# A change to a kernel

A Trainium2 kernel in raw Bass. Each change is traced through the code before it is run; then its result is given, and at the end why.

## The inputs

From the reference program:

~~~python
kernel_name = 'mk_gnn_ffn_d2_gnn_r32_c02d28'
~~~

The reference program's inputs, by name, type and shape:

~~~text
x: float32 [3125, 256]
src: int32 [50000]
dst: int32 [50000]
edge_attr_64: float32 [50000, 64]
L0_gnn_w1: float32 [256, 128]
L0_gnn_b1: float32 [128]
L0_gnn_w2: float32 [128, 256]
L0_gnn_b2: float32 [256]
L0_gnn_gcn_w: float32 [256, 1]
L0_gnn_gcn_b: float32 [1]
L0_ffn_W_gat: float32 [256, 16]
L0_ffn_att_src: float32 [4, 4]
L0_ffn_att_dst: float32 [4, 4]
L0_ffn_b_gat: float32 [16]
L0_ffn_ln_gamma: float32 [16]
L0_ffn_ln_beta: float32 [16]
L0_ffn_W1: float32 [4, 256, 512]
L0_ffn_b1: float32 [4, 512]
L0_ffn_W2: float32 [4, 512, 256]
L0_ffn_b2: float32 [4, 256]
L0_ffn_edge_index: int32 [2, 32768]
L1_gnn_W: float32 [256, 256]
L1_gnn_A: float32 [1, 576]
L1_ffn_gamma: float32 [256]
L1_ffn_beta: float32 [256]
L1_ffn_Wr: float32 [256, 8]
L1_ffn_br: float32 [8]
L1_ffn_W1: float32 [8, 256, 512]
L1_ffn_b1: float32 [8, 512]
L1_ffn_W2: float32 [8, 512, 256]
L1_ffn_b2: float32 [8, 256]
~~~

## The kernel

This version passes the check below. Parts that the changes do not touch are left out, as marked.

~~~python
from contextlib import ExitStack
import concourse.bass as bass
from concourse import mybir
F32 = mybir.dt.float32
BF16 = mybir.dt.bfloat16
I32 = mybir.dt.int32
ALU = mybir.AluOpType
ACT = mybir.ActivationFunctionType
AX_X = mybir.AxisListType.X
N = 3125
P = 125
J = N // P
D = 256
# ... lines 14 to 18 left out
HEADS = 4
HX = HEADS * NE0
HF = HX + HEADS
HW = HF + HEADS
HALF = 16
# ... lines 24 to 36 left out
SW = 10
# ... lines 38 to 44 left out
PART = 4
# ... lines 46 to 60 left out
YS = 4
ZS = 4
ROWS_I = 4096
SPLIT = 112
PARTS = (slice(0, SPLIT), slice(SPLIT, P))
ROUND = 12582912.0
EPS = 1e-5
BN = 6
NODE_GROUPS = tuple((j, min(j + 4, J)) for j in range(0, J, 4))
class Link:
    def __init__(self, eng, sem):
        self.eng, self.sem, self.n = eng, sem, 0
# ... lines 73 to 83 left out
class Memory:
    def __init__(self, nc, ctx, prefix=""):
        self.nc, self.ctx, self.prefix, self.sems = nc, ctx, prefix, []
        ctx.callback(self.clear)
    def clear(self):
        if self.sems:
            self.nc.clear_and_free_semaphores(self.sems)
            self.nc.all_engine_barrier()
    def sb(self, name, shape, dt=F32):
        return self.ctx.enter_context(self.nc.sbuf_tensor(self.prefix + name, shape, dt))
    def ps(self, name, shape, dt=F32):
        return self.ctx.enter_context(self.nc.psum_tensor(self.prefix + name, shape, dt))
    def sem(self, name):
        self.sems.append(self.nc.alloc_semaphore(self.prefix + name))
        return self.sems[-1]
# ... lines 99 to 113 left out
class NodeNorm:
# ... lines 115 to 124 left out
    def begin(self, v, link, x, g):
        j0, j1 = NODE_GROUPS[g]
        for j in range(j0, j1):
            v.bn_stats(self.st[:, j, :], x[:, j, :]).then_inc(link.sem, 1)
        link.loop_end(j1 - j0)
        v.wait_ge(link.sem, link.n)
        for j in range(j0, j1):
            v.bn_aggr(self.mv[:, j, :], self.st[:, j, :]).then_inc(link.sem, 1)
        link.loop_end(j1 - j0)
        v.wait_ge(link.sem, link.n)
        v.tensor_scalar(self.var[:, j0:j1], self.mv[:, j0:j1, 1], self.scale, self.bias, ALU.mult, ALU.add).then_inc(self.var_ready, 1)
    def root(self, act, g):
        j0, j1 = NODE_GROUPS[g]
        act.wait_ge(self.var_ready, g + 1)
        act.activation(self.std[:, j0:j1], self.var[:, j0:j1], ACT.Sqrt).then_inc(self.std_ready, 1)
    def turn_over(self, v, link, g):
        j0, j1 = NODE_GROUPS[g]
# ... lines 142 to 145 left out
    def apply(self, act, xl, x, g):
        j0, j1 = NODE_GROUPS[g]
        act.wait_ge(self.rstd_ready, g + 1)
        for j in range(j0, j1):
            act.activation(xl[:, j, :], x[:, j, :], ACT.Identity, bias=self.shift[:, j:j + 1],
                           scale=self.rstd[:, j:j + 1]).then_inc(self.xl_ready, 1)
    def end(self, v, link, xl, x, g, ready=None):
        j0, j1 = NODE_GROUPS[g]
        v.wait_ge(self.std_ready, g + 1)
        link(v.reciprocal(self.rstd[:, j0:j1], self.std[:, j0:j1]))
        for j in range(j0, j1):
            v.tensor_scalar(xl[:, j, :], x[:, j, :], self.mv[:, j, 0:1], self.rstd[:, j:j + 1],
                            ALU.subtract, ALU.mult).then_inc(ready or self.xl_ready, 1)
def turn_group(pe, c, ps, xl_ready, ps_free, turned, g, others=0):
    j0, j1 = NODE_GROUPS[g]
    pe.wait_ge(xl_ready, j1 - others)
    for k in range(K):
        if g:
            pe.wait_ge(ps_free, (g - 1) * K + k + 1)
        for j in range(j0, j1):
            ins = pe.transpose(ps[k][:, (j - j0) * P:(j - j0 + 1) * P], c.xl[:, j, k * 128:(k + 1) * 128], c.ident[0:P, 0:P])
        ins.then_inc(turned, 1)
def keep_warm(pe, c, ps, count):
    for _ in range(count):
        pe.matmul(ps[:], c.zeros_b[:], c.zeros_b[:].unsqueeze(1).broadcast_to([128, 4, 128]), start=True, stop=True)
def copy_group(act, c, ps, ps_free, turned, g, scaled=None):
    j0, j1 = NODE_GROUPS[g]
    for k in range(K):
        act.wait_ge(turned, g * K + k + 1)
        to, of = c.xt[:, k, j0 * P:j1 * P], ps[k][:, 0:(j1 - j0) * P]
        if scaled is None:
            ins = act.copy(to, of)
        else:
            ins = act.activation(to, of, ACT.Identity, bias=scaled[:, 1, k:k + 1], scale=scaled[:, 0, k:k + 1])
# ... lines 180 to 186 left out
def constants(nc, c, io):
    with ExitStack() as ctx:
        m = Memory(nc, ctx, "constants_")
# ... lines 190 to 194 left out
        with nc.Block() as block:
            @block.sync
            def _(sp):
# ... lines 198 to 204 left out
                sp.dma_start(c.last_rows[last:LP].rearrange("p k q -> p (k q)")[:, 0:rest],
                             io["dst"][last * 4 * QW:E1].unsqueeze(0)).then_inc(c.last_in, 16)
                for part in PARTS:
                    sp.dma_start(c.x[part], io["x"].rearrange("(p j) d -> p j d", j=J)[part]).then_inc(c.x_in, 16)
            @block.gpsimd
            def _(pool):
# ... lines 211 to 215 left out
            def _(v):
                link = Link(v, chain)
                v.wait_ge(iotas, 2)
                link(v.tensor_copy(c.row[:], row_i[:]))
                link(v.tensor_copy(c.col[:], col_i[:]))
                link(v.tensor_copy(c.row_b[:], c.row[:, 0:128]))
# ... lines 222 to 228 stand in the diff
        self.src_i = m.sb("ids_src_i", [Q2, T2], I32)
        self.dst_hi = m.sb("ids_dst_hi", [Q2, T2])
        self.dst_lo = m.sb("ids_dst_lo", [Q2, T2], BF16)
# ... lines 232 to 244 left out
    def tensor(self, pe, c, banks):
        pe.wait_ge(self.rows_ready, 1)
        for rows, bank in zip((self.rows_f[:, 0, :, :], self.rows_hi, self.rows_lo), banks):
            for b in range(C2):
                ins = pe.transpose(bank[:, b * R2:(b + 1) * R2], rows[:, b, :], c.ident[:])
        ins.then_inc(self.turned, 1)
    def split(self, v, link):
        v.wait_ge(self.ids_in, 32)
        link(v.tensor_copy(self.rows_f[:], self.rows_i[:]))
        link(v.tensor_scalar(self.rows_hi[:], self.rows_f[:, 1, :, :], -float(J // 2), 1.0 / J, ALU.add, ALU.mult))
        link(v.tensor_scalar(self.rows_hi[:], self.rows_hi[:], ROUND, -ROUND, ALU.add, ALU.add))
        v.scalar_tensor_tensor(self.rows_lo[:], self.rows_hi[:], -float(J), self.rows_f[:, 1, :, :], ALU.mult, ALU.add).then_inc(self.rows_ready, 1)
        v.tensor_copy(self.rows_hi_b[:], self.rows_hi[:]).then_inc(self.hi_ready, 1)
    def keep(self, v, banks):
        v.wait_ge(self.turned, 1)
        for to, bank in zip((self.src_i, self.dst_hi, self.dst_lo), banks):
            v.tensor_copy(to[:], bank[:, 0:T2])
def block_gcn(nc, c, io, keep, of_weights):
    with ExitStack() as ctx:
        m = Memory(nc, keep, "gcn_")
        local = Memory(nc, ctx, "gcn_")
# ... lines 266 to 308 left out
        mean = m.sb("mean", [128, K])
        hidden = m.sb("hidden", [128, 1])
        hidden_row = m.sb("hidden_row", [128, P])
        gate1 = m.sb("gate1", [P, D])
        val, val_rest = tab.edge, per_item
        zeros = gate1[0:1, :]
        last_i = m.sb("last_i", [1, 2, EP - E1], I32)
        looked = [local.ps(f"looked{i}", [128, 512]) for i in range(4)]
        parts = [local.ps(f"parts{i}", [128, 512]) for i in range(3)]
        ps_gate = local.ps("ps_gate", [128, 512])
        ps_h, ps_turn, ps_warm = looked[0:2], looked[2:4], ps_gate
# ... lines 320 to 335 left out
        hot_ready, counted, per_item_ready, item_rows_turned, item_rows_ready, nodes_summed = (
            m.sem(n) for n in ("hot_ready", "counted", "per_item_ready", "item_rows_turned", "item_rows_ready", "nodes_summed"))
        hot_t_ready, looked_up, looked_free = m.sem("hot_t_ready"), m.sem("looked_up"), m.sem("looked_free")
        val_ready, added, hd_ready = m.sem("val_ready"), m.sem("added"), m.sem("hd_ready")
        spa_in, spa_ready, xl_ready = m.sem("spa_in"), m.sem("spa_ready"), m.sem("xl_ready")
        zeroed, table_out = m.sem("zeroed"), m.sem("table_out")
        chain = m.sem("gcn_chain")
        span = lambda i: slice(i * GI, (i + 1) * GI)
        with ExitStack() as edges:
            e = Memory(nc, edges, "gcn_")
            hot = e.sb("hot", [QW, IG, 128], BF16)
            hi_lines = [e.sb(f"hi_line{i}", [128, GI * QW], BF16) for i in range(2)]
            with ExitStack() as products:
                f = Memory(nc, products, "gcn_")
# ... lines 350 to 352 left out
            with ExitStack() as early:
                f = Memory(nc, early, "gcn_")
# ... lines 355 to 362 left out
            with ExitStack() as doubled:
                f = Memory(nc, doubled, "gcn_")
                dst2 = f.sb("dst2", [QW, IG, 2], BF16)
                lo2 = f.sb("lo2", [QW, IG, 2], BF16)
# ... lines 367 to 373 stand in the diff
        norm = NodeNorm(local)
        xl = local.sb("xl", [P, J, D])
        c.xt = local.sb("xt", [128, K, N])
        grown = local.sb("grown", [P, 2, 4, D])
        groups = len(NODE_GROUPS)
        early = groups - 2
        with nc.Block() as block:
            @block.sync
            def _(sp):
                sp.dma_start(gcn_w[:], io["L0_gnn_gcn_w"].rearrange("d o -> o d").broadcast_to([P, D])).then_inc(gcn_in, 16)
                sp.dma_start(gcn_b[:], io["L0_gnn_gcn_b"].unsqueeze(0).broadcast_to([P, 1])).then_inc(gcn_in, 16)
                sp.dma_start(w1[:], io["L0_gnn_w1"].rearrange("(k p) r -> p k r", p=128)).then_inc(gate_in, 16)
                sp.dma_start(w2[:], io["L0_gnn_w2"]).then_inc(gate_in, 16)
                sp.dma_start(b1[:], io["L0_gnn_b1"].unsqueeze(1)).then_inc(gate_in, 16)
                sp.dma_start(b2[:], io["L0_gnn_b2"].unsqueeze(0)).then_inc(gate_in, 16)
                sp.dma_start(w_gat[:, :, 0:HX], io["L0_ffn_W_gat"].rearrange("(k p) r -> p k r", p=128)).then_inc(w_in, 16)
                for i, name in enumerate(("L0_ffn_att_src", "L0_ffn_att_dst")):
                    sp.dma_start(att[:, i, :], io[name].rearrange("h e -> (h e)").unsqueeze(0).broadcast_to([128, HX])).then_inc(w_in, 16)
# ... lines 392 to 399 left out
                for i in range(BI):
# ... lines 401 to 404 left out
                    sp.dma_start(hi_lines[i % 3][:], lines[i:i + 1, :].broadcast_to([128, GI * QW])).then_inc(line_in[i % 3], 16)
                sp.wait_ge(w_out, 16)
                sp.dma_start(tab.w_line[0:1, :], c.w_dram.unsqueeze(0)).then_inc(w_line_in, 16)
# ... lines 408 to 415 left out
            def _(pool):
                pool.memset(zeros, 0.0).then_inc(zeroed, 1)
                pool.memset(last_i[:, 0, :], 0).then_inc(zeroed, 1)
                pool.memset(last_i[:, 1, :], N).then_inc(zeroed, 1)
                pool.wait_ge(zeroed, 3)
                pool.dma_start(c.src_pad[E1:EP].unsqueeze(0), last_i[:, 0, :]).then_inc(table_out, 16)
                pool.dma_start(c.dst_pad[E1:EP].unsqueeze(0), last_i[:, 1, :]).then_inc(table_out, 16)
                pool.dma_start(c.x_rows[0:1, :], zeros).then_inc(table_out, 16)
                pool.wait_ge(table_out, 48)
                pool.wait_ge(c.padded, 32)
                pool.wait_ge(items_ready, 1)
                table = lambda ap: ap.rearrange("(t q) -> t q", q=QW)
                for i, (of, done) in enumerate(((c.dst_pad, dst_in), (c.src_pad, src_in))):
                    for k in range(I4):
                        at = bass.IndirectOffsetOnAxis(ap=tab.item_t_i[:, k:k + 1], axis=0)
                        pool.indirect_dma_start(rows_i[:, i, k, :], None, table(of), at).then_inc(done, 16)
# ... lines 432 to 435 left out
            def _(act):
# ... lines 437 to 446 left out
                act.wait_ge(mean_turned, 1)
                act.copy(mean[:], ps_gate[:, D:D + K]).then_inc(mean_ready, 1)
                act.wait_ge(var_ready, 2)
                act.activation(std[:, 1, :], deg[:], ACT.Sqrt).then_inc(std_ready, 1)
                act.wait_ge(table_out, 48)
                act.wait_ge(gate_sum, 1)
                act.activation(gate1[:], ps_gate[0:P, 0:D], ACT.Sigmoid).then_inc(gate_ready, 1)
                act.wait_ge(added, 1)
                def normed(j0, j1):
                    for j in range(j0, min(j1, J)):
                        act.activation(xl[:, j, :], c.x[:, j, :], ACT.Identity, bias=shift[:, j:j + 1],
# ... lines 458 to 461 left out
                for g in range(groups + 2):
                    normed(AHEAD + 4 * g, AHEAD + 4 * g + 4)
                    if g < groups:
                        norm.root(act, g)
                    if 1 <= g <= early:
                        norm.apply(act, c.xl, c.x, g - 1)
# ... lines 468 to 470 left out
            def _(pe):
# ... lines 472 to 480 left out
                for rows, bank in ((src_rows, parts[1]), (src_lo, parts[2])):
                    for k in range(I4):
                        ins = pe.transpose(bank[:, k * 128:(k + 1) * 128], rows[:, k, :], c.ident[:])
# ... lines 484 to 514 left out
                def look(i):
# ... lines 516 to 518 left out
                    for g in range(GI):
                        for part in range(3):
                            ins = pe.matmul(looked[i % 4][:, g * J:(g + 1) * J], hi_hot_t[:, i % 2, g * QW:(g + 1) * QW],
                                            hd_b[:, part, :], start=(part == 0), stop=(part == 2))
# ... lines 523 to 542 left out
                keep_warm(pe, c, ps_warm, 12)
                def product(g):
                    pe.wait_ge(turn_free, (g + 1) * K)
                    for j in range(*NODE_GROUPS[g]):
                        to = ps_h[j // HALF][:, (j % HALF) * HW:(j % HALF + 1) * HW]
                        for k in range(K):
                            ins = pe.matmul(to[0:P], c.xt[:, k, j * P:(j + 1) * P], w_gat[:, k, :], start=(k == 0), stop=(k == K - 1))
                    ins.then_inc(h_summed, 1)
                for g in range(groups):
                    if g < early:
                        turn_group(pe, c, ps_turn, norm.xl_ready, turn_free, turned, g)
                    else:
                        turn_group(pe, c, ps_turn, norm.late_ready, turn_free, turned, g, NODE_GROUPS[early][0])
                    keep_warm(pe, c, ps_warm, 3)
                    if g:
                        product(g - 1)
                product(groups - 1)
            @block.vector
            def _(v):
# ... lines 562 to 565 left out
                link(v.tensor_scalar(fifth, c.row[:, 0:P], -(P // J // 2), J / P, ALU.add, ALU.mult))
# ... lines 567 to 602 left out
                v.scalar_tensor_tensor(src_lo[:], src_hi[:], -float(J), src_rows[:], ALU.mult, ALU.add).then_inc(src_ready, 1)
# ... lines 604 to 653 left out
                v.tensor_copy(hidden_row[:], hidden[:, 0:1].broadcast_to([128, P])).then_inc(hidden_ready, 1)
# ... lines 655 to 721 left out
                v.wait_ge(h_summed, groups)
# ... lines 723 to 759 left out
def block_gat_edges(nc, c, io):
    with ExitStack() as ctx:
# ... lines 762 to 772 left out
        found = m.sb("found", [Q2, 2, G2, HEADS, J])
# ... lines 774 to 787 left out
        beside = m.ps("beside", [Q2, 512])
        rows = [turned[s][:, 0:G2 * HF].rearrange("q (g f) -> q g f", f=HF) for s in range(2)]
# ... lines 790 to 796 left out
        gathered = [m.sem(f"ge_gathered{i}") for i in range(S2)]
        some = lambda i, n: bass.ds(i, n) if not isinstance(i, int) else slice(i, i + n)
        with nc.Block() as block:
            @block.sync
            def _(sp):
                lines = c.hi_line_dram2.rearrange("(b e) -> b e", e=G2 * Q2)
                for s in range(2):
                    sp.dma_start(hi_line[:, s, :], lines[s:s + 1, :].broadcast_to([P, G2 * Q2])).then_inc(line_in[s], 16)
                for i, name in enumerate(("L0_ffn_b_gat", "L0_ffn_ln_gamma", "L0_ffn_ln_beta")):
                    sp.dma_start(params[:, i, :], io[name].unsqueeze(0).broadcast_to([P, HX])).then_inc(s_["par_in"], 16)
                def load(b, s):
                    sp.wait_ge(s_["hot_t_ready"], b * 2 + (s - 1))
                    sp.dma_start(hi_line[:, s, :], lines[bass.ds(b * 2 + s, 1), :].broadcast_to([P, G2 * Q2])).then_inc(line_in[s], 16)
# ... lines 810 to 818 left out
            def _(pool):
                for i in range(B2):
# ... lines 821 to 823 left out
                    for u in range(G2):
                        at = bass.IndirectOffsetOnAxis(ap=src_i[:, i * G2 + u:i * G2 + u + 1], axis=0)
                        pool.indirect_dma_start(ring[:, slot, u, :], None, c.h_table, at).then_inc(gathered[slot], 16)
            @block.scalar
            def _(act):
                act.wait_ge(s_["self_in"], 1)
                act.activation(own_rows[:, :, HX:HF], own[:, 1, :, :], ACT.Exp).then_inc(s_["self_done"], 1)
                with act.Fori(0, B2 // 2) as b:
                    for s in range(2):
                        act.wait_ge(s_["exp_ready"], b * 2 + (s + 1))
                        act.activation(rows[s][:, :, HX:HF], below[:, s, :, :], ACT.Exp).then_inc(s_["exp_done"], 1)
# ... lines 835 to 839 left out
            def _(pe):
# ... lines 841 to 867 left out
            def _(v):
# ... lines 869 to 894 left out
                def find(i, s, slot):
# ... lines 896 to 903 left out
                    v.tensor_reduce(a_dst_e[:, s, :, :], found[:, s, :, :, :], AX_X, ALU.add).then_inc(s_["found_done"], 1)
                def logits(i, s, slot, seen):
                    v.wait_ge(s_["found_done"], i + 1)
                    v.tensor_tensor(logit[:, s, 1, :, :], a_dst_e[:, s, :, :], spread(c.most[:], 1, [Q2, G2, HEADS]), ALU.add)
                    v.wait_ge(gathered[slot], seen)
# ... lines 909 to 917 left out
                def scale_rows(i, s, slot):
                    v.wait_ge(s_["exp_done"], i + 1)
                    v.tensor_tensor(rows[s][:, :, 0:HX].rearrange("q t (h e) -> q t h e", e=NE0), ring[:, slot, :, 0:HX].rearrange("q t (h e) -> q t h e", e=NE0),
                                    spread(rows[s][:, :, HX:HF], 3, [Q2, G2, HEADS, NE0]), ALU.mult).then_inc(s_["ring_free"], 1)
                def lay_out(i, s, slot, g0=0, g1=G2):
                    v.wait_ge(s_["ring_free"], i + 1)
                    v.tensor_tensor(payload[:, s, g0:g1, :].rearrange("q g (j f) -> q g j f", f=HF),
                                    spread(lo_hot[:, slot, g0:g1, :], 3, [Q2, g1 - g0, J, HF]),
                                    spread(rows[s][:, g0:g1, :], 2, [Q2, g1 - g0, J, HF]), ALU.mult).then_inc(s_["payload_ready"], 1)
# ... lines 927 to 971 left out
def route(v, link, c, experts, scratch, count_ready, counted, ps_cnt):
    e = experts
    count, triangle, before, size, start, run, used, slot, reset = scratch
    chosen = c.chosen[:, 0:e, :]
    flat = lambda ap: ap.rearrange("p e j -> p (e j)")
    v.tensor_scalar(triangle[:], c.row[0:P, 0:P], c.col[0:P, :], None, ALU.is_gt)
# ... lines 978 to 992 left out
def expert_of_tile(v, link, c, experts, tiles, start, later, passed, expert_of, known):
    e = experts
    link(v.tensor_tensor(later[:], spread(start[0:1, 1:e], 1, [1, tiles, e - 1]),
                         spread(c.row[0:1, 0:tiles], 2, [1, tiles, e - 1]), ALU.is_le))
# ... lines 997 to 999 left out
def invert(v, link, c, tiles, slot, scratch, hots_ready, turned_back, ps_inv, rows_ready, meanwhile):
    slot_t, slot_r, pair, slot_t2, slot_r2, pair_2, hot_r, hot_t, hot_v, found, second, from_i, to_i = scratch
# ... lines 1002 to 1005 left out
    v.tensor_scalar(pair[:, 0, :], c.row[0:P, 0:J], 1.0, None, ALU.add)
    link(v.tensor_scalar(pair[:, 1, :], c.row[0:P, 0:J], 33.0, None, ALU.add))
    twice = lambda ap: ap.unsqueeze(2).broadcast_to([P, pairs, 2])
# ... lines 1009 to 1012 left out
    by_two = lambda ap, n: ap.unsqueeze(2).broadcast_to([P, J, n // 2, 2])
    row_two = lambda n: c.row_b[0:P, 0:n].rearrange("p (n u) -> p n u", u=2).unsqueeze(1).broadcast_to([P, J, n // 2, 2])
# ... lines 1015 to 1023 left out
    link(v.tensor_copy(found[:], ps_inv[:, 0:2 * tiles].rearrange("p (i t) -> p i t", t=tiles)))
    v.scalar_tensor_tensor(second[:, 1, :], found[:, 1, :], 0.5, c.trash[:, 0:tiles], ALU.is_lt, ALU.mult)
    link(v.tensor_scalar(second[:, 0, :], found[:, 1, :], 32.5, None, ALU.is_gt))
    link(v.scalar_tensor_tensor(found[:, 1, :], second[:, 0, :], -32.0, found[:, 1, :], ALU.mult, ALU.add))
    link(v.scalar_tensor_tensor(second[:, 2, :], found[:, 0, :], float(J), found[:, 1, :], ALU.mult, ALU.add))
    v.tensor_copy(from_i[:], second[:, 2, :]).then_inc(rows_ready, 1)
# ... lines 1030 to 1036 stand in the diff
    v.tensor_copy(to_i[:], four).then_inc(rows_ready, 1)
class ExpertWeights:
    def __init__(self, nc, ctx, pre, experts, scaled=False):
        m = Memory(nc, ctx, pre + "_")
# ... lines 1041 to 1048 left out
    def load(self, sp, io):
        e_hc = self.experts * self.hc
        sp.dma_start(self.b1_rows[:], io[self.pre + "_b1"].rearrange("e (k p) -> (e k) p", p=128)).then_inc(self.b_in, 16)
        sp.dma_start(self.b2[:], io[self.pre + "_b2"].unsqueeze(0).broadcast_to([128, self.experts, D])).then_inc(self.w_in, 16)
# ... lines 1053 to 1057 left out
    def store_rows(self, sp, c):
        nodes = c.x_rows[1:N + 1, :].rearrange("(p j) d -> p j d", j=J)
        for part in PARTS:
            sp.dma_start(nodes[part], c.xl[part]).then_inc(self.x_out, 16)
# ... lines 1062 to 1072 stand in the diff
            ins.then_inc(done, 1)
            v.wait_ge(done, g + 1)
        else:
            link(ins)
class ToOutput:
    def __init__(self, nc, c, io, m, banks):
# ... lines 1079 to 1085 stand in the diff
        pass
    def begin_vector(self, v, link):
        pass
    def gpsimd(self, pool):
        pass
    def tensor(self, pe, y_ready, seen, gathered):
        pass
    def scalar(self, act):
        pass
# ... lines 1095 to 1103 stand in the diff
                sp.dma_start(out[part, j0:j1, :], c.x[part, j0:j1, :]).then_inc(self.stored, 16)
        sp.wait_ge(self.stored, 16 * len(NODE_GROUPS) * len(PARTS))
# ... lines 1106 to 1113 stand in the diff
        self.turn, self.z_banks, (self.ps_w, self.ps_cols, self.ps_wa, self.warm, self.ps_a) = banks
        self.norm = NodeNorm(m)
        self.w = m.sb("z_w", [128, K, D])
# ... lines 1117 to 1121 left out
         self.z_summed, self.z_copied, self.kept, self.ones_set, self.ad_ready, self.ad_out) = (m.sem("z_" + n) for n in (
            "w_in", "a_turned", "a_ready", "w_turned", "w_ready", "wa_summed", "wt_ready", "turned", "turn_free",
            "z_summed", "z_copied", "kept", "ones_set", "ad_ready", "ad_out"))
# ... lines 1125 to 1131 stand in the diff
        sp.dma_start(self.w[:], self.io["L1_gnn_W"].rearrange("(k p) c -> p k c", p=128)).then_inc(self.w_in, 16)
        sp.dma_start(self.a_rows[:], self.io["L1_gnn_A"][0, 0:2 * D].rearrange("(k p) -> k p", p=128)).then_inc(self.w_in, 16)
    def begin_tensor(self, pe):
# ... lines 1135 to 1148 left out
    def sync(self, sp, gathered, x_ready):
        c = self.c
        groups = len(NODE_GROUPS)
        def load(g):
# ... lines 1153 to 1161 stand in the diff
            for part in PARTS:
                sp.dma_start(c.z_table.rearrange("(p j) f -> p j f", j=J)[part, j0:j1, :],
                             self.z[part, g % ZS, 0:j1 - j0, :]).then_inc(self.z_out[g % ZS], 16)
        for g in range(groups):
            load(g)
        for g in range(groups):
# ... lines 1168 to 1171 left out
        for s in range(ZS):
            sp.wait_ge(self.z_out[s], 16 * len(PARTS) * len(range(s, groups, ZS)))
    def tensor(self, pe, y_ready, seen, gathered):
        c, groups = self.c, len(NODE_GROUPS)
        for k in range(K):
            for f in range(K):
                ins = pe.matmul(self.ps_wa[:, 2 * k:2 * k + 2], self.w[:, f, k * 128:(k + 1) * 128], self.a_cols[:, :, f],
# ... lines 1179 to 1181 left out
        early = groups - 2
        def product(g):
            pe.wait_ge(self.turn_free, (g + 1) * K)
            for j in range(*NODE_GROUPS[g]):
                if j >= len(self.z_banks):
                    pe.wait_ge(self.z_copied, j - len(self.z_banks) + 1)
                for k in range(K):
                    ins = pe.matmul(self.z_banks[j % len(self.z_banks)][0:P, 0:ZF - 1], self.xt[:, k, g % 2, j % 4 * P:(j % 4 + 1) * P], self.wt[:, k, :],
# ... lines 1190 to 1203 stand in the diff
        c.tables.tensor(pe, c)
    def scalar(self, act):
        c, norm, groups = self.c, self.norm, len(NODE_GROUPS)
        early = groups - 2
        def turn_back(g):
            j0, j1 = NODE_GROUPS[g]
            if g >= 2:
                act.wait_ge(self.z_summed, NODE_GROUPS[g - 2][1])
            for k in range(K):
                act.wait_ge(self.turned, g * K + k + 1)
                act.copy(self.xt[:, k, g % 2, 0:(j1 - j0) * P], self.turn[k][:, 0:(j1 - j0) * P]).then_inc(self.turn_free, 1)
        def keep(g):
            if g >= ZS:
                act.wait_ge(self.z_out[g % ZS], 16 * len(PARTS) * (g // ZS))
                act.wait_ge(self.kept, g - ZS + 1)
            for j in range(*NODE_GROUPS[g]):
# ... lines 1220 to 1234 stand in the diff
        v.tensor_copy(self.a_cols.rearrange("p s k -> p (s k)"), self.ps_cols[:, 0:2 * K]).then_inc(self.a_ready, 1)
    def vector(self, v, link, gathered, x_ready):
        c, norm, groups = self.c, self.norm, len(NODE_GROUPS)
# ... lines 1238 to 1240 left out
        v.tensor_copy(self.wt[:, :, D:D + 2], self.ps_wa[:, 0:2 * K].rearrange("p (k s) -> p k s", k=K)).then_inc(self.wt_ready, 1)
        early = groups - 2
        def take(g):
            if g >= ZS:
                v.wait_ge(self.z_out[g % ZS], 16 * len(PARTS) * (g // ZS))
                v.wait_ge(self.kept, g - ZS + 1)
            for j in range(*NODE_GROUPS[g]):
                v.wait_ge(self.z_summed, j + 1)
                if j == NODE_GROUPS[early][0]:
                    v.wait_ge(self.z_copied, j)
                v.tensor_copy(self.z[:, g % ZS, j % 4, 1:ZF], self.z_banks[j % len(self.z_banks)][0:P, 0:ZF - 1]).then_inc(self.z_copied, 1)
        def keep(g):
            j0, j1 = NODE_GROUPS[g]
# ... lines 1254 to 1264 stand in the diff
            norm.end(v, link, c.xl, c.x, g, norm.late_ready)
        for g in range(groups - ZS - 1, early):
            keep(g)
        for g in range(early, groups):
            take(g)
            keep(g)
        c.tables.vector(v, link, c)
        v.wait_ge(self.kept, groups)
        v.sem_inc(self.ad_ready, 1)
        link(v.tensor_reduce(c.most_of[0:P, 0:1], self.scores[:, 0, :], AX_X, ALU.max))
def block_experts(nc, c, io, pre, experts, edge_table, wts, tail_of):
# ... lines 1276 to 1278 left out
    groups = len(NODE_GROUPS)
    assert tiles % XS == 0 and tiles % YB == 0
    with ExitStack() as ctx:
        m = Memory(nc, ctx, pre + "_")
        count = m.sb("count", [P, experts])
        triangle = m.sb("triangle", [P, P])
        before = m.sb("before", [P, experts])
# ... lines 1286 to 1324 left out
        xs_in = [m.sem(f"xs_in{i}") for i in range(XS)]
        xs_turned, xs_t_ready, w1_ready, up_done, hidden_ready, down_done, y_ready = (
# ... lines 1327 to 1333 stand in the diff
            h = Memory(nc, hots, pre + "_")
            slot_t2 = h.sb("slot_t2", [P, 2 * J, 2], BF16)
# ... lines 1336 to 1341 left out
        with nc.Block() as block:
            @block.sync
            def _(sp):
                if edge_table is not None:
                    tail.begin_sync(sp)
                    sp.dma_start(attr_w[:], io["L1_gnn_A"][:, 2 * D:2 * D + FE].broadcast_to([R1, FE])).then_inc(attr_w_in, 16)
# ... lines 1348 to 1355 left out
                if edge_table is not None:
                    sp.wait_ge(attr_done, chunks)
                    sp.dma_start(edge_table[0:E1].rearrange("(r q) -> r q", r=R1), attr_out[:]).then_inc(attr_stored, 16)
                    sp.dma_start(edge_table[E1:EP].unsqueeze(0), attr_out[R1 - 1:R1, E1 // R1 - (EP - E1):]).then_inc(attr_stored, 16)
# ... lines 1360 to 1362 left out
                tail.sync(sp, gathered, x_ready)
            @block.gpsimd
            def _(pool):
                pool.wait_ge(wts.x_out, wts.stored)
                pool.wait_ge(rows_ready, 1)
                def fetch(t):
                    pool.indirect_dma_start(xs[:, t % XS, :], None, c.x_rows,
# ... lines 1370 to 1373 left out
                for t in range(tiles):
# ... lines 1375 to 1378 left out
                    pool.indirect_dma_start(c.y_rows, bass.IndirectOffsetOnAxis(ap=to_i[:, t:t + 1], axis=0),
# ... lines 1380 to 1384 left out
            def _(pe):
# ... lines 1386 to 1435 left out
                tail.tensor(pe, y_ready, tiles + 2, gathered)
            @block.scalar
            def _(act):
# ... lines 1439 to 1450 left out
            def _(v):
# ... lines 1452 to 1539 left out
def block_windows(nc, c, io):
    with ExitStack() as ctx:
# ... lines 1542 to 1567 left out
        part = [m.ps(f"part{i}", [P, 512]) for i in range(PART)]
# ... lines 1569 to 1573 left out
        gathered = [m.sem(f"gathered{i}") for i in range(SW)]
# ... lines 1575 to 1577 left out
        with nc.Block() as block:
            @block.sync
            def _(sp):
                lines = c.dst_line_dram[0:IP * QW].rearrange("(b e) -> b e", e=GL * QW)
                def load(i, s):
                    sp.dma_start(dst_line[:, s, :], lines[some(i, 1), :].broadcast_to([128, GL * QW])).then_inc(line_in[s], 16)
                sp.dma_start(ad_rows[:], c.ad_dram.rearrange("(w d) -> w d", d=P)).then_inc(ad_in, 16)
                sp.dma_start(w_rows[:], c.w_dram.unsqueeze(0).broadcast_to([J, I4 * 128])).then_inc(ad_in, 16)
                for s in range(LS):
                    load(s, s)
                for part in PARTS:
                    sp.dma_start(c.x_table.rearrange("(p j) d -> p j d", j=J)[part], c.x[part]).then_inc(x_stored, 16)
# ... lines 1590 to 1593 left out
                sp.wait_ge(x_stored, 16 * len(PARTS))
                for part in PARTS:
                    sp.dma_start(c.x[part], c.x_table.rearrange("(w d) f -> d w f", d=P)[part]).then_inc(x_in, 16)
            @block.gpsimd
            def _(pool):
                for g in range(GW):
# ... lines 1600 to 1602 left out
                    for u in range(size(g)):
                        at = bass.IndirectOffsetOnAxis(ap=tab.src_i[:, g * UW + u:g * UW + u + 1], axis=0)
                        pool.indirect_dma_start(ring[:, s, u, :], None, c.z_table, at).then_inc(gathered[s], 16)
# ... lines 1606 to 1608 left out
            def _(pe):
                pe.wait_ge(w_hot_ready, 1)
                pe.matmul(part[0][:], ad_rows[:], w_hot[:], start=True, stop=True).then_inc(ad_spread, 1)
# ... lines 1612 to 1632 left out
            def _(act):
# ... lines 1634 to 1642 left out
            def _(v):
# ... lines 1644 to 1683 left out
                def logits(g, s, half, seen):
                    now, n = some(g * UW, size(g)), size(g)
                    v.wait_ge(gathered[s], seen)
# ... lines 1687 to 1697 left out
                def add(g, s, u, pack, w0):
# ... lines 1699 to 1702 left out
                    row = acc[:, bass.ds(w, 1), :].squeeze(1)
                    v.tensor_tensor(row, part[(s * UW + u) % PART][:, 0:D + 1], row, ALU.add).then_inc(part_free, 1)
# ... lines 1705 to 1730 left out
                v.wait_ge(x_in, 16 * len(PARTS))
# ... lines 1732 to 1736 left out
def block_router(nc, c, io):
    with ExitStack() as ctx:
        m = Memory(nc, ctx, "router_")
        norm = NodeNorm(m, 1.0 + EPS, EPS * EPS)
# ... lines 1741 to 1752 left out
        with nc.Block() as block:
            @block.sync
            def _(sp):
                for i, name in enumerate(("L1_ffn_gamma", "L1_ffn_beta")):
                    sp.dma_start(affine[i * K:(i + 1) * K, :], io[name].rearrange("(k p) -> k p", p=128)).then_inc(affine_in, 16)
                sp.dma_start(wr[:], io["L1_ffn_Wr"].rearrange("(k p) e -> p k e", p=128)).then_inc(w_in, 16)
                sp.dma_start(br[:], io["L1_ffn_br"].unsqueeze(0).broadcast_to([P, NE1])).then_inc(w_in, 16)
                c.wts.load(sp, io)
                sp.wait_ge(norm.xl_ready, J)
                c.wts.store_rows(sp, c)
            @block.scalar
            def _(act):
                norm.root(act, 0)
# ... lines 1766 to 1768 left out
                for g in range(len(NODE_GROUPS)):
                    if g + 1 < len(NODE_GROUPS):
                        norm.root(act, g + 1)
# ... lines 1772 to 1775 left out
            def _(pe):
                def product(g):
                    pe.wait_ge(turn_free, (g + 1) * K)
                    for j in range(*NODE_GROUPS[g]):
# ... lines 1780 to 1785 left out
                keep_warm(pe, c, ps_warm, 16)
                turn_group(pe, c, ps_turn, norm.xl_ready, turn_free, turned, 0)
                pe.wait_ge(w_in, 32)
                for g in range(1, len(NODE_GROUPS)):
                    turn_group(pe, c, ps_turn, norm.xl_ready, turn_free, turned, g)
                    keep_warm(pe, c, ps_warm, 3)
                    product(g - 1)
                product(len(NODE_GROUPS) - 1).then_inc(summed, 1)
            @block.vector
            def _(v):
                link = Link(v, chain)
                norm.begin(v, link, c.x, 0)
                for g in range(len(NODE_GROUPS)):
                    if g + 1 < len(NODE_GROUPS):
                        norm.begin(v, link, c.x, g + 1)
                    norm.end(v, link, c.xl, c.x, g)
# ... lines 1802 to 1807 left out
def program(nc, io, stages=4):
    with ExitStack() as ctx:
        m = Memory(nc, ctx)
# ... lines 1811 to 1813 left out
        c.row = m.sb("row", [128, 128])
# ... lines 1815 to 1818 left out
        c.trash = m.sb("trash", [128, most_tiles])
# ... lines 1820 to 1839 left out
        c.x_rows = nc.dram_tensor("x_rows", [N + 1, D], F32, kind="Internal").ap()
        c.y_rows = nc.dram_tensor("y_rows", [2 * ROWS_I + most_tiles * 128, D], F32, kind="Internal").ap()
        def with_xt(block):
            with ExitStack() as inner:
                c.xt = Memory(nc, inner).sb(block.__name__ + "_xt", [128, K, N])
                block(nc, c, io)
        with ExitStack() as of_tables:
            c.tables = WindowTables(Memory(nc, of_tables, "tables_"))
            c.last_rows = c.tables.w_line[0:LP].rearrange("p (k q) -> p k q", q=QW)
            constants(nc, c, io)
            with ExitStack() as of_gcn:
                with ExitStack() as of_weights:
                    block_gcn(nc, c, io, of_gcn, of_weights)
                    block_gat_edges(nc, c, io)
# ... lines 1854 to 1860 stand in the diff
_INS = ['x', 'src', 'dst', 'edge_attr_64', 'L0_gnn_w1', 'L0_gnn_b1', 'L0_gnn_w2', 'L0_gnn_b2', 'L0_gnn_gcn_w',
        'L0_gnn_gcn_b', 'L0_ffn_W_gat', 'L0_ffn_att_src', 'L0_ffn_att_dst', 'L0_ffn_b_gat', 'L0_ffn_ln_gamma',
# ... lines 1863 to 1880 left out
~~~

## The check

Each version is built for the chip and then run in the instruction-level simulator with its race detector on. The run must end, and the outputs must be finite and agree with the reference within bounds. A version can fail by a data race, a semaphore race, a deadlock, NaN or inf, wrong values, a read of memory that it has not written, or a refusal by the build. The simulator fills memory that was never written with NaN and refuses most reads of bytes that still belong to an earlier tile.

## Change 1, to the kernel above

~~~diff
--- before.py
+++ after.py
@@ -222,7 +222,7 @@
                 link(v.tensor_scalar(c.ident[:], c.row[:, 0:128], c.col[:, 0:1], None, ALU.is_equal))
                 link(v.memset(c.ones[:], 1.0))
                 link(v.tensor_scalar(c.trash[:], c.row[:, 0:c.trash.shape[1]], 128.0, c.col[:, 0:1], ALU.mult, ALU.add))
-                link(v.tensor_scalar(c.trash[:], c.trash[:], float(2 * ROWS_I + 4 * (P - 1)), None, ALU.add))
+                link(v.tensor_scalar(c.trash[:], c.trash[:], float(2 * ROWS_I + 4 * 127), None, ALU.add))
                 link(v.memset(c.zeros_b[:], 0.0))
 class EdgeIds:
     def __init__(self, m):
@@ -367,7 +367,8 @@
             hi_hot_t = e.sb("hi_hot_t", [P, 2, GI * QW], BF16)
             found = e.sb("found", [QW, GI, J])
             by_fifth = found[0:P, 0:P // J, :]
-        c.xl = Memory(nc, keep).sb("xl_nodes", [P, J, D])
+        c.xl_all = Memory(nc, keep).sb("xl_nodes", [128, J, D])
+        c.xl = c.xl_all[0:P]
         ids = c.ids = EdgeIds(m)
         c.wts = ExpertWeights(nc, of_weights, "L0_ffn", NE0)
         ids.scratch(local)
@@ -1030,7 +1031,7 @@
     four = second[:, 3, :]
     link(v.tensor_scalar(four, found[:, 1, :], -2.5, 0.25, ALU.add, ALU.mult))
     link(v.tensor_scalar(four, four, ROUND, -ROUND, ALU.add, ALU.add))
-    link(v.scalar_tensor_tensor(four, four, float(4 * (P - 1)), found[:, 1, :], ALU.mult, ALU.add))
+    link(v.scalar_tensor_tensor(four, four, float(4 * 127), found[:, 1, :], ALU.mult, ALU.add))
     link(v.scalar_tensor_tensor(four, found[:, 0, :], 4.0, four, ALU.mult, ALU.add))
     link(v.scalar_tensor_tensor(four, second[:, 0, :], float(ROWS_I), four, ALU.mult, ALU.add))
     link(v.tensor_tensor(four, four, second[:, 1, :], ALU.add))
@@ -1062,11 +1063,12 @@
         self.stored = 16 * len(PARTS)
 def back_rows(c, i, g):
     j0, j1 = NODE_GROUPS[g]
-    row = i * ROWS_I + 1 + g * 4 * P
-    return c.y_rows[row:row + 4 * P, :].rearrange("(p j) d -> p j d", j=4)[:, 0:j1 - j0, :]
-def add_backs(v, link, c, g, done, backs):
+    row = i * ROWS_I + 1 + g * 4 * 128
+    return c.y_rows[row:row + 4 * 128, :].rearrange("(p j) d -> p j d", j=4)[:, 0:j1 - j0, :]
+def add_backs(v, link, c, g, gathered, done, backs):
     j0, j1 = NODE_GROUPS[g]
     for i, back in enumerate(backs):
+        v.wait_ge(gathered[i][g], 16)
         for j in range(j0, j1):
             ins = v.scalar_tensor_tensor(c.x[:, j, :], back(j), c.gate[:, i, j:j + 1], c.x[:, j, :], ALU.mult, ALU.add)
         if i:
@@ -1079,7 +1081,7 @@
         self.c, self.io, self.m = c, io, m
         self.stored = m.sem("out_stored")
     def late(self, m):
-        self.y_back = m.sb("y_back", [P, J, D])
+        self.y_back = m.sb("y_back", [128, J, D])
     def begin_tensor(self, pe):
         pass
     def begin_scalar(self, act):
@@ -1095,9 +1097,8 @@
     def sync(self, sp, gathered, x_ready):
         c, out = self.c, self.io["out"].rearrange("(w d) f -> d w f", d=P)
         for g, (j0, j1) in enumerate(NODE_GROUPS):
-            for i, to in enumerate((c.xl, self.y_back)):
-                for part in PARTS:
-                    sp.dma_start(to[part, j0:j1, :], back_rows(c, i, g)[part]).then_inc(gathered[g], 16)
+            for i, to in enumerate((c.xl_all, self.y_back)):
+                sp.dma_start(to[:, j0:j1, :], back_rows(c, i, g)).then_inc(gathered[i][g], 16)
         for g, (j0, j1) in enumerate(NODE_GROUPS):
             sp.wait_ge(x_ready, g + 1)
             for part in PARTS:
@@ -1106,8 +1107,7 @@
     def vector(self, v, link, gathered, x_ready):
         c = self.c
         for g in range(len(NODE_GROUPS)):
-            v.wait_ge(gathered[g], 16 * 2 * len(PARTS))
-            add_backs(v, link, c, g, x_ready, (lambda j: c.xl[:, j, :], lambda j: self.y_back[:, j, :]))
+            add_backs(v, link, c, g, gathered, x_ready, (lambda j: c.xl[:, j, :], lambda j: self.y_back[0:P, j, :]))
 class ToZ:
     def __init__(self, nc, c, io, m, banks):
         self.c, self.io, self.m = c, io, m
@@ -1125,7 +1125,7 @@
         self.z_out = [m.sem(f"z_out{i}") for i in range(ZS)]
         c.tables.scratch(m, self.ps_a)
     def late(self, m):
-        self.y_back = m.sb("y_back", [P, YS, 4, D])
+        self.y_back = m.sb("y_back", [128, YS, 4, D])
         self.xt = m.sb("z_xt", [128, K, 2, 4 * P])
         self.z = m.sb("z", [P, ZS, 4, ZF])
     def begin_sync(self, sp):
@@ -1153,9 +1153,8 @@
             j0, j1 = NODE_GROUPS[g]
             if g >= YS:
                 sp.wait_ge(x_ready, g - YS + 1)
-            for i, to in enumerate((c.xl[:, j0:j1, :], self.y_back[:, g % YS, 0:j1 - j0, :])):
-                for part in PARTS:
-                    sp.dma_start(to[part], back_rows(c, i, g)[part]).then_inc(gathered[g], 16)
+            for i, to in enumerate((c.xl_all[:, j0:j1, :], self.y_back[:, g % YS, 0:j1 - j0, :])):
+                sp.dma_start(to, back_rows(c, i, g)).then_inc(gathered[i][g], 16)
         def store(g):
             j0, j1 = NODE_GROUPS[g]
             sp.wait_ge(self.z_copied, j1)
@@ -1190,14 +1189,15 @@
                                     start=(k == 0), stop=(k == K - 1))
                 ins.then_inc(self.z_summed, 1)
         pe.wait_ge(self.wt_ready, 1)
-        pe.wait_ge(gathered[0], 16 * 2 * len(PARTS))
+        pe.wait_ge(gathered[0][0], 16)
         keep_warm(pe, c, self.ps_wa, 32)
         for g in range(groups):
             if g < early:
                 turn_group(pe, c, self.turn, self.norm.xl_ready, self.turn_free, self.turned, g)
             else:
                 turn_group(pe, c, self.turn, self.norm.late_ready, self.turn_free, self.turned, g, NODE_GROUPS[early][0])
-            keep_warm(pe, c, self.ps_wa, 4)
+            if g < early:
+                keep_warm(pe, c, self.ps_wa, 2)
             if g:
                 product(g - 1)
         product(groups - 1)
@@ -1220,15 +1220,15 @@
                 act.wait_ge(self.z_summed, j + 1)
                 act.copy(self.z[:, g % ZS, j % 4, 1:ZF], self.z_banks[j % len(self.z_banks)][0:P, 0:ZF - 1]).then_inc(self.z_copied, 1)
         act.wait_ge(self.ones_set, 1)
-        for g in range(groups + 3):
+        for g in range(groups + 1):
+            if 1 <= g <= early:
+                norm.apply(act, c.xl, c.x, g - 1)
             if g < groups:
                 norm.root(act, g)
-            if 1 <= g <= early:
-                norm.apply(act, c.xl, c.x, g - 1)
-            if 2 <= g <= groups + 1:
-                turn_back(g - 2)
-            if 3 <= g < early + 3:
+            if 3 <= g:
                 keep(g - 3)
+            if g:
+                turn_back(g - 1)
     def begin_vector(self, v, link):
         c = self.c
         v.wait_ge(self.a_turned, 1)
@@ -1254,11 +1254,10 @@
             v.wait_ge(self.z_copied, j1)
             v.tensor_copy(self.scores[:, :, j0:j1], self.z[:, g % ZS, 0:j1 - j0, D + 1:D + 3].rearrange("p j s -> p s j")).then_inc(self.kept, 1)
         for g in range(groups):
-            v.wait_ge(gathered[g], 16 * 2 * len(PARTS))
-            add_backs(v, link, c, g, x_ready, (lambda j: c.xl[:, j, :], lambda j: self.y_back[:, g % YS, j % 4, :]))
-            norm.begin(v, link, c.x, g)
+            add_backs(v, link, c, g, gathered, x_ready, (lambda j: c.xl[:, j, :], lambda j: self.y_back[0:P, g % YS, j % 4, :]))
             if 1 <= g <= early:
                 norm.turn_over(v, link, g - 1)
+            norm.begin(v, link, c.x, g)
             if g > ZS:
                 keep(g - ZS - 1)
         for g in range(early, groups):
@@ -1327,7 +1326,7 @@
             m.sem(n) for n in ("xs_turned", "xs_t_ready", "w1_ready", "up_done", "hidden_ready", "down_done", "y_ready"))
         y_out = [m.sem(f"y_out{i}") for i in range(YB)]
         chain, x_ready, known = m.sem("chain"), m.sem("x_ready"), m.sem("known")
-        gathered = [m.sem(f"gathered{i}") for i in range(groups)]
+        gathered = [[m.sem(f"gathered{i}_{g}") for g in range(groups)] for i in range(2)]
         tail = tail_of(nc, c, io, m, (ps_x, ps_h + ps_y, (*ps_y, ps_cnt, ps_h[1], ps_inv)))
         one = lambda t: bass.ds(t, 1) if not isinstance(t, int) else slice(t, t + 1)
         with ExitStack() as hots:
@@ -1854,7 +1853,8 @@
                     block_experts(nc, c, io, "L0_ffn", NE0, c.edge_table, c.wts, ToZ)
             block_windows(nc, c, io)
         with ExitStack() as of_xl:
-            c.xl = Memory(nc, of_xl).sb("xl_windows", [P, J, D])
+            c.xl_all = Memory(nc, of_xl).sb("xl_windows", [128, J, D])
+            c.xl = c.xl_all[0:P]
             c.wts = ExpertWeights(nc, of_xl, "L1_ffn", NE1, scaled=True)
             with_xt(block_router)
             block_experts(nc, c, io, "L1_ffn", NE1, None, c.wts, ToOutput)
~~~

### Trace

1. The hunks, in order.
   - `c.trash` base becomes 2*ROWS_I + 4*127.
   - `c.xl_all` is [128, J, D] and `c.xl` is its first 125 partitions (twice: `xl_nodes`, `xl_windows`).
   - `invert` multiplies the group by 508 in place of 496.
   - `back_rows` has a pitch of 512 rows per group.
   - `add_backs` waits on `gathered[i][g]` at 16.
   - `y_back` gets 128 partitions in both tails.
   - Both `sync` loads become one DMA per source.
   - PE waits on `gathered[0][0]`, and `keep_warm` shrinks.
   - ToZ's ScalarE loop is reordered and shortened.
   - ToZ's VectorE loop puts `turn_over(g - 1)` before `begin(g)`.
   - `gathered` becomes 2 x 7 semaphores.

2. Scatter index. J = 25 gives 7 groups, the last being (24, 25). `invert` gathers from 25*found0 + found1, so node (p, j) has found0 = p and found1 = j + 1.
   - j = 0: (1 - 2.5)*0.25 = -0.375, group 0. Row 0*508 + 1 + 4p = 1 + 4p.
   - j = 13: (14 - 2.5)*0.25 = 2.875, group 3. Row 1524 + 14 + 4p = 1538 + 4p.
   - j = 24: 22.5*0.25 = 5.625, group 6. Row 3048 + 25 + 4p = 3073 + 4p.
   
   `back_rows` reads 1 + 512g + 4p + (j - 4g). For j = 13 that is 1 + 1536 + 1 + 4p = 1538 + 4p; for j = 24 it is 3073 + 4p. Writer and reader agree.

3. Trash rows. An empty slot has found1 = 0 and (by the gather formula and zero row 0) found0 = 0. The group rounds from -0.625 to -1, giving -508. `c.trash` adds 8192 + 508 + 128t + p, so the row is 8192 + 128t + p. The last is 8192 + 128*most_tiles - 1, inside `y_rows`. The two constants cancel exactly in fp32.

4. Bounds of the wider read. For g = 6, i = 0 the slice is rows 3073 to 3584, below 4096. For i = 1 it ends at 7680, below 8192. No trash row and no other half is touched. The rearranged slice is [128, n, 256], equal to `to[:, j0:j1, :]` and to `self.y_back[:, g % YS, 0:j1 - j0, :]`.

5. Who writes partitions 125 to 127? Rows 1 + 512g + 500 to 1 + 512g + 511 get no scatter, since p stops at 124. In the simulator these DRAM bytes are NaN, and the DMA puts them into `c.xl_all` and `y_back`. Do they reach arithmetic? `add_backs` takes `c.xl[:, j, :]`, which is `c.xl_all[0:P]`, and `self.y_back[0:P, ...]`. `turn_group` and `store_rows` use `c.xl`. The output comes from `c.x`, which has 125 partitions. No compute operand names partitions 125 to 127. What remains is a plain copy out of unwritten DRAM, which may be refused by itself; the Trainium skill does not say, and no printed line initialises those rows. This stays a risk.

6. Space. A tile with fewer partitions reserves the same bytes on all 128, so 125 to 128 costs nothing per partition. Start partition 0 stays the same for every engine operand.

7. Semaphores. Each of the 14 `gathered` receives one DMA increment of 16, and the waits are for 16. The Trainium skill on DMA engines says that only the full 16 means the data has landed; one transfer per semaphore satisfies this. Seven more semaphores are allocated, and the total is in left-out lines.

8. Slot reuse. `load(4)` waits `x_ready` >= 1. That increment follows `v.wait_ge(gathered[1][0], 16)` and the last read of slot 0. `load(6)` waits for 3, after group 2. For `c.xl`, each group's columns are loaded once; `apply(g)` writes them only after `rstd_ready`, which VectorE posts after `add_backs(g)`. No open overlap.

9. Vector order. Iteration g now runs `add_backs(g)`, `turn_over(g-1)`, `begin(g)`. `add_backs` ends with `v.wait_ge(done, g + 1)`, so `bn_stats` still reads finished x. `turn_over(g-1)` needs `root(g-1)`, which needs `begin(g-1)` from the previous iteration. `begin(g)` writes `st`, `mv` and `var` of other columns. It closes.

10. ScalarE counts, g = 0..7: `apply` 0..4, `root` 0..6, `keep` 0..4 (g = 3..7), `turn_back` 0..6 (g = 1..7). The old bounds gave the same sets.

11. Does the new order lock up?
    - g = 1: `apply(0)` needs vector iteration 1, which needs `root(0)` from g = 0. `turn_back(0)` needs PE `turn_group(0)`, fed by `apply(0)`.
    - g = 4: `keep(1)` needs `product(1)`. PE reaches it after `turn_group(2)`, fed by `apply(2)` at g = 3, with `turn_free` 4 from `turn_back(1)` at g = 2. The banks need `keep(0)` of g = 3 if four `z_banks` are used. `turn_back(3)` then waits for `z_summed` 8, already seen by `keep(1)`.
    - g = 6: `root(6)` needs `begin(6)`. Vector iterations 5 and 6 call `keep(0)` and `keep(1)`, waiting for `z_copied` 4 and 8, supplied at scalar g = 3 and 4. `turn_back(5)` needs `late_ready` 4 from `norm.end(5)`, whose `root(5)` ran at g = 5.
    - g = 7: `keep(4)` needs `z_out[0]` at 32 and `kept` 1, from `store(0)` and vector `keep(0)`. It needs `product(4)`, issued after `turn_group(5)` and with `turn_free` 10 from g = 5. `turn_back(6)` needs `turn_group(6)`, which PE issues before `product(5)`; its `ps_free` 12 came at g = 6.
    
    No cycle.

12. Buffers under that order. `xt` slot g % 2 is still guarded by `z_summed`, and the turned banks by `turn_free`. `keep_warm` still writes `ps_wa` after `wt_ready`, posted by the copy out of it. Fewer warm matmuls remove no wait. PE's `gathered[0][0]` wait only starts the warm-up; it guards no operand.

13. Weighing. Index arithmetic, trash offset, slot reuse and the scalar reorder all close. The riskiest new access is the copy of never-written `y_rows` rows into partitions 125 to 127. Its values are contained by `c.xl = c.xl_all[0:P]` and `self.y_back[0:P, ...]`. The likely forecast is a pass; if not, the unwritten read is what would be met first.

Verdict before the run: it passes the check (chance of passing: 75 in 100).

### Result

The version produced NaN or inf.

~~~text
NonfiniteError: y_rows has 3072 nan elements, 2.34375%
~~~

## Trying a fix

Step 5 found it: one load reads 128 x 4 x 256 = 131072 elements, and partitions 125 to 127 hold 3 x 4 x 256 = 3072 of them, 2.34375%. Writing those twelve rows per group and half once, in `block_gcn`, keeps each 128-partition load.

~~~diff
--- before.py
+++ after.py
@@ -416,5 +416,5 @@
             @block.gpsimd
             def _(pool):
-                pool.memset(zeros, 0.0).then_inc(zeroed, 1)
+                pool.memset(gate1[0:4 * (128 - P), :], 0.0).then_inc(zeroed, 1)
                 pool.memset(last_i[:, 0, :], 0).then_inc(zeroed, 1)
                 pool.memset(last_i[:, 1, :], N).then_inc(zeroed, 1)
@@ -424,4 +424,8 @@
                 pool.dma_start(c.x_rows[0:1, :], zeros).then_inc(table_out, 16)
                 pool.wait_ge(table_out, 48)
+                for i in range(2):
+                    for g in range(groups):
+                        unused = i * ROWS_I + 1 + g * 4 * 128 + 4 * P
+                        pool.dma_start(c.y_rows[unused:unused + 4 * (128 - P), :], gate1[0:4 * (128 - P), :]).then_inc(table_out, 16)
                 pool.wait_ge(c.padded, 32)
                 pool.wait_ge(items_ready, 1)
@@ -450,5 +454,5 @@
                 act.wait_ge(var_ready, 2)
                 act.activation(std[:, 1, :], deg[:], ACT.Sqrt).then_inc(std_ready, 1)
-                act.wait_ge(table_out, 48)
+                act.wait_ge(table_out, 48 + 16 * 2 * groups)
                 act.wait_ge(gate_sum, 1)
                 act.activation(gate1[:], ps_gate[0:P, 0:D], ACT.Sigmoid).then_inc(gate_ready, 1)
~~~

All 14 gaps in `y_rows` become zero before either expert block, and no scatter index reaches them. ScalarE waits for 272 before it overwrites `gate1`, so the stores have landed. The new increments follow the wait for 48, which keeps that count sound. The remaining risks are a left-out early use of `gate1` rows 1 to 11, another left-out use of `table_out`, and a later fault that the NaN hid. Chance of passing: 82 in 100.

The patched version passed the check.

The run confirms that the unwritten rows which the loads read were the fault and that no later one was hidden; the patched version was not run on a chip. The patch only quiets the check: no printed compute operand uses the rows that it zeroes, so it changes no computed value. Both 128-partition loads stay. It adds 14 small stores before the Pool's gathers, and the Sigmoid into `gate1` waits for them. In the last group a load names only three of the twelve rows, so nine zeroed rows there go unread.

## Why change 1 failed

The deciding rule comes from the check: a read of memory that the program has not written can fail a version, and such memory holds NaN in the simulator. The DMA's source read is such a read, whether or not a compute instruction uses the copied bytes. Before the change the pitch `4 * P` and the slices of `PARTS`, which end at 125, kept every load on scattered rows.

On a chip the copy would move stale HBM bytes into partitions 125 to 127. The printed compute operands stop at `c.xl_all[0:P]` and `self.y_back[0:P, ...]`, so only the checker objects; not run on a chip.

The trace in hindsight. Step 5 reached the place and named the rows correctly, then asked whether the NaN reaches arithmetic and left the copy itself as "a risk". Step 13 turned that into "Its values are contained by `c.xl = c.xl_all[0:P]`" and a likely pass.

The unchecked assumption was that NaN matters only when a compute instruction consumes it. The question belonged to the stated check, not to the chip. With unwritten rows in every load, the forecast should have been a failure, with only its kind open: NaN, or a read of memory that was not written.

The recounts in steps 2, 3, 7, 8, 10 and 11 hold; the patched version leaves what they cover unchanged and passes.

To carry over. When a load is widened from the used partitions to all 128, list who writes every added source row in DRAM before the load. Slicing the destination afterwards does not save the copy from this check.
